# A change to a kernel

A Trainium2 kernel in Tile for eight cores. Each change is traced through the code before it is run; then its result is given, and at the end why.

## The inputs

From the reference program:

~~~python
kernel_name = 'mk_early_fusion_d1_tok_img1024_r4_8daf4b'
~~~

The reference program's inputs, by name, type and shape, before any split over the cores:

~~~text
x: bfloat16 [32, 3, 96, 96]
txt: bfloat16 [32, 32, 256]
L0_tok_ln1_g: bfloat16 [768]
L0_tok_ln1_b: bfloat16 [768]
L0_tok_W_proj: bfloat16 [768, 256]
L0_tok_b_proj: bfloat16 [256]
L0_tok_ln2_g: bfloat16 [256]
L0_tok_ln2_b: bfloat16 [256]
L0_tok_cls_token: bfloat16 [1, 1, 256]
L0_tok_pos_emb: bfloat16 [1, 37, 256]
L0_attn_q_w: bfloat16 [16, 64, 256]
L0_attn_q_b: bfloat16 [16, 1, 64]
L0_attn_k_w: bfloat16 [16, 64, 256]
L0_attn_k_b: bfloat16 [16, 1, 64]
L0_attn_v_w: bfloat16 [16, 64, 256]
L0_attn_v_b: bfloat16 [16, 1, 64]
L0_attn_l_w: bfloat16 [256, 1024]
L0_attn_l_b: bfloat16 [1, 256]
L0_ffn_w_g: bfloat16 [256, 8]
L0_ffn_c_fc: bfloat16 [8, 256, 1024]
L0_ffn_c_proj: bfloat16 [8, 1024, 256]
~~~

## The kernel

This version passes the check below.

~~~python
from contextlib import ExitStack
from concourse import bass, mybir
BF = mybir.dt.bfloat16
F32 = mybir.dt.float32
U32 = mybir.dt.uint32
ACT = mybir.ActivationFunctionType
ALU = mybir.AluOpType
AX = mybir.AxisListType
PSUM = bass.MemoryType.PSUM
D = 256
NI = 4
S = 69
H = 16
E = 8
C = 128
CAP = 690
EPS = 1e-5
GROUPS = [list(range(8))]
P = 128
T = 3
R = 92
def input_shard_spec():
    ax = ("core_a", "core_b", "hbm")
    return {"x": (ax, None, None, None), "txt": (ax, None, None)}
def kernel(tc, ins, outs):
    with ExitStack() as ctx:
        _body(tc, tc.nc, {k: t[:] for k, t in ins.items()}, outs[0][:], ctx)
def _body(tc, nc, ins, out, ctx):
    pid = nc.gpsimd.partition_id()
    cst = ctx.enter_context(tc.tile_pool(name="cst", bufs=1))
    wk = ctx.enter_context(tc.tile_pool(name="wk", bufs=3))
    ms = ctx.enter_context(ExitStack())
    pas = ctx.enter_context(ExitStack())
    pa = pas.enter_context(tc.tile_pool(name="pa", bufs=1))
    psA = ctx.enter_context(ExitStack())
    mm = psA.enter_context(tc.tile_pool(name="mm", bufs=3, space=PSUM))
    sgp = psA.enter_context(tc.tile_pool(name="sgp", bufs=2, space=PSUM))
    def pair(shape=(P, 2, 512), dt=F32):
        return mm.tile(list(shape), dt, name="pp", tag="pp")
    def bank(shape=(P, 512), dt=F32):
        return sgp.tile(list(shape), dt, name="sg", tag="sg")
    ms.enter_context(tc.manual_schedule())
    sync, act, vec, pool, pe_ = nc.sync, nc.scalar, nc.vector, nc.gpsimd, nc.tensor
    xv = ins["x"].rearrange("b c (h p) v -> c b h (p v)", p=16)
    xs = pa.tile([72, 1536], BF, name="xs")
    for c, eng in enumerate((sync, act, pool)):
        eng.dma_start(out=xs[c * 24:(c + 1) * 24, :], in_=xv[c])
    wp = pa.tile([P, 2, 3, D], BF, name="wp")
    sync.dma_start(out=wp[:], in_=ins["L0_tok_W_proj"].rearrange("(a q c) e -> q a (c e)", a=2, c=3))
    g1 = pa.tile([P, 2, 3], BF, name="g1")
    b1 = pa.tile([P, 2, 3], BF, name="b1")
    act.dma_start(out=g1[:], in_=ins["L0_tok_ln1_g"].rearrange("(a q c) -> q a c", a=2, c=3))
    act.dma_start(out=b1[:], in_=ins["L0_tok_ln1_b"].rearrange("(a q c) -> q a c", a=2, c=3))
    act.preload_act_table_set("natural_log_exp_and_others")
    ones = cst.tile([P, P], BF, name="ones")
    vec.memset(ones[:], 1.0)
    zr = cst.tile([P, 512], BF, name="zr")
    vec.memset(zr[:], 0.0)
    ident = cst.tile([P, P], BF, name="ident")
    pool.memset(ident[:], 1.0)
    pool.affine_select(out=ident[:], in_=ident[:], pattern=[[-1, P]], compare_op=ALU.is_equal, fill=0.0, base=0, channel_multiplier=1)
    def warm(n):
        ps = bank()
        for _ in range(n):
            pe_.matmul(ps[:], lhsT=ones[:], rhs=zr[:], start=True, stop=True)
    tr = pa.tile([66, 2, D], BF, name="tr")
    ta = pa.tile([66, 2, D], BF, name="ta")
    tv = ins["txt"].rearrange("(g a) j d -> a j g d", a=2)
    vec.memset(ta[:], 0.0)
    for a in range(2):
        sync.dma_start(out=tr[a * 33:a * 33 + 32], in_=tv[a])
        pool.dma_start(out=tr[a * 33 + 32:a * 33 + 33], in_=ins["L0_tok_cls_token"][0].unsqueeze(1).broadcast_to([1, 2, D]))
    for a in range(2):
        pool.dma_start(out=ta[a * 33 + 32:a * 33 + 33], in_=ins["L0_tok_pos_emb"][0, 0:1, :].unsqueeze(1).broadcast_to([1, 2, D]))
    pos = pa.tile([72, D], BF, name="pos")
    for a in range(2):
        pool.dma_start(out=pos[a * 36:(a + 1) * 36, :], in_=ins["L0_tok_pos_emb"][0, 1:37, :])
    def bload(name, src, p, n, eng):
        t = pa.tile([p, n], BF, name=name)
        eng.dma_start(out=t[:], in_=src.partition_broadcast(p))
        return t
    bp = pa.tile([1, D], BF, name="bp")
    act.dma_start(out=bp[:], in_=ins["L0_tok_b_proj"].unsqueeze(0))
    g2 = bload("g2", ins["L0_tok_ln2_g"], 72, D, act)
    b2 = bload("b2", ins["L0_tok_ln2_b"], 72, D, act)
    lb = bload("lb", ins["L0_attn_l_b"].rearrange("o d -> (o d)"), 72, D, sync)
    wqkv = []
    def wload(nm):
        t = pa.tile([P, 8, D], BF, name=f"w{nm}")
        sync.dma_start(out=t[:], in_=ins[f"L0_attn_{nm}_w"].rearrange("h p d -> (h p) d").rearrange("(m r) d -> r m d", r=P))
        wqkv.append(t)
    wload("q")
    wload("k")
    qb = pa.tile([P, 8], BF, name="qb")
    kb = pa.tile([P, 8], BF, name="kb")
    sync.dma_start(out=qb[:], in_=ins["L0_attn_q_b"].rearrange("(m a) o p -> (a o p) m", a=2))
    sync.dma_start(out=kb[:], in_=ins["L0_attn_k_b"].rearrange("(m a) o p -> (a o p) m", a=2))
    wload("v")
    vb = pa.tile([1, 1024], BF, name="vb")
    sync.dma_start(out=vb[:], in_=ins["L0_attn_v_b"].rearrange("h o p -> o (h p)"))
    wl = pa.tile([P, 2, 1024], BF, name="wl")
    sync.dma_start(out=wl[:], in_=ins["L0_attn_l_w"].rearrange("(a r) f -> r a f", r=P))
    wg = cst.tile([P, 2, E], BF, name="wg")
    sync.dma_start(out=wg[:], in_=ins["L0_ffn_w_g"].rearrange("(k p) e -> p k e", p=P))
    w1 = []
    w2 = []
    def eload(e):
        a = cst.tile([P, 2, 1024], BF, name=f"w1_{e}")
        b = cst.tile([P, 8, D], BF, name=f"w2_{e}")
        sync.dma_start(out=a[:], in_=ins["L0_ffn_c_fc"][e].rearrange("(k p) f -> p k f", p=P))
        sync.dma_start(out=b[:], in_=ins["L0_ffn_c_proj"][e].rearrange("(f p) d -> p f d", p=P))
        w1.append(a)
        w2.append(b)
    def rsqrt(dst, var, eps=EPS):
        act.activation(out=dst, in_=var, func=ACT.Ln, bias=eps)
        act.activation(out=dst, in_=dst, func=ACT.Exp, scale=-0.5)
    xT = pa.tile([P, 2, NI, 96], BF, name="xT")
    kT = pa.tile([P, 8, NI, 96], BF, name="kT")
    vec.memset(xT[:, :, :, S:96], 0.0)
    vec.memset(kT[:, :, :, S:96], 0.0)
    warm(7)
    xp = pa.tile([P, 2, 3, NI, 36], BF, name="xp")
    xq = pa.tile([P, 2, 3, NI, 36], BF, name="xq")
    xr = [pa.tile([72, 6, 8, 16], BF, name=f"xr{a}") for a in range(2)]
    wpg = pa.tile([P, 2, 3, D + 2], BF, name="wpg")
    g1f = pa.tile([P, 2, 3], F32, name="g1f")
    bb = pa.tile([P, 6, 72], BF, name="bb")
    pool.memset(wpg[:, :, :, D:D + 1], 1.0)
    pool.tensor_copy(out=g1f[:], in_=g1[:])
    pool.tensor_copy(out=bb[:], in_=b1[:].rearrange("p a c -> p (a c)").unsqueeze(2).broadcast_to([P, 6, 72]))
    def wscale(j, eng):
        a, c = divmod(j, 3)
        if eng is act:
            act.mul(out=wpg[:, a, c, 0:D], in_=wp[:, a, c, :], mul=g1f[:, a, c:c + 1])
        else:
            eng.tensor_scalar(out=wpg[:, a, c, 0:D], in0=wp[:, a, c, :], scalar1=g1f[:, a, c:c + 1], scalar2=None, op0=ALU.mult)
    psx = pair((P, 2, 1024), BF)
    for a in range(2):
        vec.tensor_copy(out=xr[a][:], in_=xs[:, a * 768:(a + 1) * 768].rearrange("p (y w q) -> p w y q", y=8, w=6))
        for w in range(6):
            pe_.transpose(psx[:, a, w * 72:(w + 1) * 72], xr[a][:, w].rearrange("p y q -> p (y q)"), ident[:72, :72])
    for a in range(2):
        pv = psx[:, a, 0:432].rearrange("p (w z h) -> p z h w", h=6, z=12)
        vec.tensor_copy(out=xp[:, a].rearrange("p c b (h w) -> p (c b) h w", w=6), in_=pv)
    for j, eng in enumerate((vec, vec, vec, vec, act, act)):
        wscale(j, eng)
    for a in range(2):
        act.activation(out=xq[:, a], in_=xp[:, a], func=ACT.Square)
    h = [pa.tile([72, D], F32, name=f"h{j}") for j in range(4)]
    st_ps = pair()
    z = pair()
    cols = lambda t, j, g: t[:, j // 3, j % 3, 2 * g:2 * g + 2, :].rearrange("p b s -> p (b s)")
    for j in range(6):
        pe_.matmul(st_ps[:72, 1, 0:D], lhsT=bb[:, j, :], rhs=wp[:, j // 3, j % 3, :], start=(j == 0), stop=False)
    pe_.matmul(st_ps[:72, 1, 0:D], lhsT=ones[0:1, :72], rhs=bp[:], start=False, stop=True)
    for j in range(6):
        pe_.matmul(st_ps[:72, 0, 0:D], lhsT=ones[:, :72], rhs=wpg[:, j // 3, j % 3, 0:D], start=(j == 0), stop=(j == 5))
    sT = pa.tile([72, 2, D], F32, name="sT")
    act.copy(out=sT[:], in_=st_ps[:72, :, 0:D])
    for g in range(2):
        for j in range(6):
            pe_.matmul(z[:72, g, 0:D + 1], lhsT=cols(xp, j, g), rhs=wpg[:, j // 3, j % 3, 0:D + 1], start=(j == 0), stop=(j == 5))
    sm = bank()
    for g in range(2):
        for j in range(6):
            pe_.matmul(sm[:72, g:g + 1], lhsT=cols(xq, j, g), rhs=ones[:, 0:1], start=(j == 0), stop=(j == 5))
    pb = pa.tile([72, D], F32, name="pb")
    ln = {}
    def stats(key, srcs):
        p, n = srcs[0].shape[0], len(srcs)
        st = wk.tile([R, n, 6], F32, name="st" + key)
        mv = wk.tile([R, n, 2], F32, name="mv" + key)
        rs = wk.tile([R, n], F32, name="rs" + key)
        for i, src in enumerate(srcs):
            vec.bn_stats(out=st[:p, i], in_=src)
        for i in range(n):
            vec.bn_aggr(out=mv[:p, i], in_=st[:p, i])
        rsqrt(rs[:p], mv[:p, :, 1])
        ln[key] = mv, rs
    def norm(key, i, src, dst):
        p = src.shape[0]
        mv, rs = ln[key]
        vec.tensor_scalar(out=dst, in0=src, scalar1=mv[:p, i, 0:1], scalar2=rs[:p, i:i + 1], op0=ALU.subtract, op1=ALU.mult)
    xh = {}
    def xhat(j, key):
        n = (72, 66)[j % 2]
        xh[j] = wk.tile([72, D], BF, name="xh", bufs=4)
        norm(key, j // 2, h[j][:n], xh[j][:n])
    def xtrans(kind):
        n = (72, 66)[kind]
        ps = bank((P, 2, 512), BF)
        for g in range(2):
            for k in range(2):
                pe_.transpose(ps[:, g, k * 72:k * 72 + n], xh[2 * g + kind][:n, k * P:(k + 1) * P], ident[:n, :n])
        for g in range(2):
            dst = xT[:, :, 2 * g:2 * g + 2, :]
            src = ps[:, g, 0:144].rearrange("p (k x) -> p k x", k=2)[:, :, 0:n].rearrange("p k (a b) -> p k a b", a=2)
            if kind == 0:
                vec.tensor_copy(out=dst[:, :, :, 1:37], in_=src)
            else:
                vec.tensor_copy(out=dst[:, :, :, 37:69], in_=src[:, :, :, 0:32])
                vec.tensor_copy(out=dst[:, :, :, 0:1], in_=src[:, :, :, 32:33])
    for g in range(2):
        pool.tensor_tensor(out=h[2 * g + 1][:66], in0=tr[:, g, :], in1=ta[:, g, :], op=ALU.add)
    pool.tensor_tensor(out=pb[:], in0=pos[:], in1=b2[:], op=ALU.add)
    stats("t", [h[1][:66], h[3][:66]])
    nm = wk.tile([72, 2], F32, name="nm")
    va = wk.tile([72, 2], F32, name="va")
    r1 = wk.tile([72, 2], F32, name="r1")
    vec.tensor_scalar(out=nm[:], in0=z[:72, :, D], scalar1=-1.0 / 768, scalar2=None, op0=ALU.mult)
    z1 = [wk.tile([72, D], F32, name=f"z1_{g}", bufs=1) for g in range(2)]
    zc = [wk.tile([72, D], F32, name=f"zc_{g}", bufs=1) for g in range(2)]
    vec.tensor_tensor(out=va[:], in0=nm[:], in1=nm[:], op=ALU.mult)
    vec.scalar_tensor_tensor(out=zc[0][:], in0=sT[:, 0, :], scalar=nm[:, 0:1], in1=z[:72, 0, 0:D], op0=ALU.mult, op1=ALU.add)
    vec.scalar_tensor_tensor(out=va[:], in0=sm[:72, 0:2], scalar=1.0 / 768, in1=va[:], op0=ALU.mult, op1=ALU.subtract)
    vec.scalar_tensor_tensor(out=zc[1][:], in0=sT[:, 0, :], scalar=nm[:, 1:2], in1=z[:72, 1, 0:D], op0=ALU.mult, op1=ALU.add)
    vec.tensor_scalar(out=va[:], in0=va[:], scalar1=0.0, scalar2=EPS, op0=ALU.max, op1=ALU.add)
    rsqrt(r1[:], va[:], 0.0)
    wT = [pa.tile([P, 2, 1024], BF, name=f"wT{i}") for i in range(3)]
    wps = {}
    def wtrans(i):
        wps[i] = pair((P, 2, 1024), BF)
        for k in range(2):
            for m in range(8):
                pe_.transpose(wps[i][:, k, m * P:(m + 1) * P], wqkv[i][:, m, k * P:(k + 1) * P], ident[:])
    def wevac(i, k, copy):
        copy(out=wT[i][:, k, :], in_=wps[i][:, k])
    wtrans(0)
    wtrans(1)
    wtrans(2)
    wevac(0, 0, act.copy)
    wevac(0, 1, act.copy)
    for g in range(2):
        vec.scalar_tensor_tensor(out=z1[g][:], in0=zc[g][:], scalar=r1[:, g:g + 1], in1=sT[:, 1, :], op0=ALU.mult, op1=ALU.add)
    stats("z", [z1[0][:], z1[1][:]])
    wevac(1, 0, act.copy)
    wevac(1, 1, act.copy)
    z2 = [wk.tile([72, D], F32, name=f"z2_{g}", bufs=1) for g in range(2)]
    for g in range(2):
        vec.scalar_tensor_tensor(out=z2[g][:], in0=z1[g][:], scalar=ln["z"][0][:72, g, 0:1], in1=g2[:], op0=ALU.subtract, op1=ALU.mult)
    for g in range(2):
        vec.scalar_tensor_tensor(out=h[2 * g][:], in0=z2[g][:], scalar=ln["z"][1][:72, g:g + 1], in1=pb[:], op0=ALU.mult, op1=ALU.add)
    stats("p", [h[0][:], h[2][:]])
    xhat(1, "t")
    xhat(3, "t")
    xhat(0, "p")
    xhat(2, "p")
    wevac(2, 0, act.copy)
    xtrans(1)
    xtrans(0)
    wevac(2, 1, vec.tensor_copy)
    hlc = cst.tile([R, T, D], F32, name="hlc")
    def put(src, row):
        n, o = src.shape[0], 0
        while o < n:
            t, p = divmod(row + o, R)
            c = min(n - o, R - p)
            sync.dma_start(out=hlc[p:p + c, t, :], in_=src[o:o + c])
            o += c
    eload(0)
    eload(1)
    for j in (1, 3, 0, 2):
        n = (72, 66)[j % 2]
        hl = pa.tile([72, D], F32, name=f"hl{j}")
        pool.tensor_tensor(out=hl[:n], in0=h[j][:n], in1=lb[:n], op=ALU.add)
        for a in range(2):
            row = (j // 2 * 2 + a) * S
            if j % 2 == 0:
                put(hl[a * 36:(a + 1) * 36], row + 1)
            else:
                put(hl[a * 33:a * 33 + 32], row + 37)
                put(hl[a * 33 + 32:a * 33 + 33], row)
    for e in range(2, E):
        eload(e)
    lT = pa.tile([P, 8, 2, P], BF, name="lT")
    qT = pa.tile([P, 8, NI, S], BF, name="qT")
    v = {}
    qb8 = pa.tile([P, 8], F32, name="qb8")
    kbf = pa.tile([P, 8], F32, name="kbf")
    pool.tensor_scalar(out=qb8[:], in0=qb[:], scalar1=0.125, scalar2=None, op0=ALU.mult)
    pool.tensor_copy(out=kbf[:], in_=kb[:])
    xTc = xT[:, :, :, 0:S]
    xTp = xT[:].rearrange("p k i s -> p k (i s)")
    def qk(m):
        ps = pair()
        for i in range(2):
            for k in range(2):
                pe_.matmul(ps[:, i, 0:NI * S], lhsT=wT[i][:, k, m * P:(m + 1) * P], rhs=xTc[:, k], start=(k == 0), stop=(k == 1))
        pv = ps[:, :, 0:NI * S].rearrange("p b (i s) -> p b i s", s=S)
        act.activation(out=qT[:, m], in_=pv[:, 0], func=ACT.Identity, bias=qb8[:, m:m + 1], scale=0.125)
        vec.tensor_scalar(out=kT[:, m, :, 0:S], in0=pv[:, 1], scalar1=kbf[:, m:m + 1], scalar2=None, op0=ALU.add)
    def vproj(t):
        for g in range(2):
            ps = bank()
            pe_.matmul(ps[:], lhsT=ones[0:1, :], rhs=vb[:, g * 512:(g + 1) * 512], start=True, stop=False)
            for k in range(2):
                pe_.matmul(ps[:], lhsT=xTp[:, k, t * P:(t + 1) * P], rhs=wT[2][:, k, g * 512:(g + 1) * 512], start=False, stop=(k == 1))
            for n, (i, p0, c) in enumerate(VPARTS[t]):
                v[t, i, g] = pa.tile([P, 512], BF, name=f"v{t}{i}{g}")
                if n == 0:
                    act.mul(out=v[t, i, g][:], in_=ps[:], mul=vmask[:, t, n:n + 1])
                else:
                    vec.tensor_scalar(out=v[t, i, g][:], in0=ps[:], scalar1=vmask[:, t, n:n + 1], scalar2=None, op0=ALU.mult)
    def ltrans():
        ps = pair((P, 2, 1024), BF)
        for k in range(2):
            for m in range(8):
                pe_.transpose(ps[:, k, m * P:(m + 1) * P], wl[:, k, m * P:(m + 1) * P], ident[:])
            act.copy(out=lT[:, :, k, :], in_=ps[:, k].rearrange("p (m r) -> p m r", m=8))
    PIECES = (((0, 0, 96, 0), (1, 0, 32, 96)),
              ((1, 32, 64, 0), (2, 0, 64, 64)),
              ((2, 64, 32, 0), (3, 0, 32, 32), (3, 32, 64, 64)))
    VPARTS = (((0, 0, 69), (1, 96, 32)), ((1, 0, 37), (2, 64, 64)), ((2, 0, 5), (3, 32, 69)))
    vmask = pa.tile([P, T, 2], F32, name="vmask")
    pool.memset(vmask[:], 1.0)
    for t in range(T):
        for n, (i, p0, c) in enumerate(VPARTS[t]):
            m = vmask[:, t, n:n + 1]
            if p0 > 0:
                pool.affine_select(out=m, in_=m, pattern=[[0, 1]], compare_op=ALU.is_ge, fill=0.0, base=-p0, channel_multiplier=1)
            if p0 + c < P:
                pool.affine_select(out=m, in_=m, pattern=[[0, 1]], compare_op=ALU.is_gt, fill=0.0, base=p0 + c, channel_multiplier=-1)
    cT = pa.tile([P, 8, NI * S], BF, name="cT")
    exs, en = {}, {}
    def scores(t, g):
        sp = pair()
        for a in range(4):
            m = g * 4 + a
            for (i, s0, n, p0) in PIECES[t]:
                for par in range(2):
                    r = slice(par * 64, par * 64 + 64)
                    pe_.matmul(sp[p0:p0 + n, par, a * S:(a + 1) * S], lhsT=kT[r, m, i, s0:s0 + n], rhs=qT[r, m, i, :], start=True, stop=True)
        spv = sp[:, :, 0:4 * S].rearrange("p b (a q) -> p b a q", q=S)
        mx = wk.tile([P, 2, 4], F32, name="mx")
        vec.tensor_reduce(out=mx[:], in_=spv, axis=AX.X, op=ALU.max)
        sd = wk.tile([P, 2, 4, S], F32, name="sd")
        vec.tensor_tensor(out=sd[:], in0=spv, in1=mx[:].unsqueeze(3).broadcast_to([P, 2, 4, S]), op=ALU.subtract)
        exs[t, g] = wk.tile([P, 2, 4, S], BF, name="ex", bufs=6)
        act.activation(out=exs[t, g][:], in_=sd[:], func=ACT.Exp)
    def sums(t, g):
        sm_ = wk.tile([P, 2, 4], F32, name="sum")
        vec.tensor_reduce(out=sm_[:], in_=exs[t, g][:], axis=AX.X, op=ALU.add)
        rc = wk.tile([P, 2, 4], F32, name="rc")
        vec.reciprocal(out=rc[:], in_=sm_[:])
        eng = vec if (t, g) == (0, 1) else pool
        en[t, g] = wk.tile([P, 2, 4, S], BF, name="en", bufs=6)
        eng.tensor_tensor(out=en[t, g][:], in0=exs[t, g][:], in1=rc[:].unsqueeze(3).broadcast_to([P, 2, 4, S]), op=ALU.mult)
    def context(i, g, copy):
        ts = [t for t in range(T) if (t, i, g) in v]
        cp = bank()
        for a in range(4):
            for t in ts:
                for par in range(2):
                    c = (2 * a + par) * 64
                    pe_.matmul(cp[par * 64:par * 64 + 64, a * S:(a + 1) * S], lhsT=v[t, i, g][:, c:c + 64], rhs=en[t, g][:, par, a, :], start=(t == ts[0]), stop=(t == ts[-1]))
        copy(out=cT[:, g * 4:(g + 1) * 4, i * S:(i + 1) * S], in_=cp[:, 0:4 * S].rearrange("p (a s) -> p a s", s=S))
    iot8 = cst.tile([R, E], F32, name="iot8")
    pool.iota(iot8[:], pattern=[[1, E]], base=0, channel_multiplier=0, allow_small_or_imprecise_dtypes=True)
    tri = cst.tile([R, R], BF, name="tri")
    trii = cst.tile([R, R], BF, name="trii")
    for t_, op_ in ((tri, ALU.is_gt), (trii, ALU.is_ge)):
        pool.memset(t_[:], 1.0)
        pool.affine_select(out=t_[:], in_=t_[:], pattern=[[1, R]], compare_op=op_, fill=0.0, base=0, channel_multiplier=-1)
    iot = cst.tile([R, C], BF, name="iot")
    pool.iota(iot[:], pattern=[[1, C]], base=1, channel_multiplier=0, allow_small_or_imprecise_dtypes=True)
    rm_all = cst.tile([R, 8, 8], F32, name="rm_all")
    pool.memset(rm_all[:], 1.0)
    pool.affine_select(out=rm_all[:], in_=rm_all[:], pattern=[[1, 8], [-1, 8]], compare_op=ALU.is_gt, fill=0.0, base=0, channel_multiplier=0)
    rmask = cst.tile([R, 8], F32, name="rmask")
    pool.tensor_copy(out=rmask[:], in_=rm_all[:, bass.ds(pid, 1), :].rearrange("p a b -> p (a b)"))
    h2 = cst.tile([R, T, D], F32, name="h2")
    x2 = cst.tile([R, T, D], BF, name="x2")
    top = cst.tile([R, T, 8], F32, name="top")
    tix = cst.tile([R, T, 8], U32, name="tix")
    mkb = cst.tile([R, T, 3, E], BF, name="mkb")
    def post1(lo, hi):
        op = pair()
        for t in range(lo, hi):
            for m in range(8):
                pe_.matmul(op[:R, t - lo, 0:D], lhsT=cT[:, m, t * R:(t + 1) * R], rhs=lT[:, m, :, :].rearrange("p a b -> p (a b)"), start=(m == 0), stop=(m == 7))
        for t in range(lo, hi):
            vec.tensor_tensor(out=h2[:, t], in0=op[:R, t - lo, 0:D], in1=hlc[:, t, :], op=ALU.add)
        stats(f"f{lo}", [h2[:, t] for t in range(lo, hi)])
    def post2(lo, hi):
        ps = pair((P, 2, 1024), BF)
        x2T = wk.tile([P, 2, 2, R], BF, name="x2T")
        lp = pair()
        lg = wk.tile([R, 2, E], F32, name="lg")
        for t in range(lo, hi):
            norm(f"f{lo}", t - lo, h2[:, t], x2[:, t])
            for k in range(2):
                pe_.transpose(ps[:, t - lo, k * R:(k + 1) * R], x2[:, t, k * P:(k + 1) * P], ident[:R, :R])
            act.copy(out=x2T[:, t - lo].rearrange("p k r -> p (k r)"), in_=ps[:, t - lo, 0:2 * R])
            for k in range(2):
                pe_.matmul(lp[:R, t - lo, 0:E], lhsT=x2T[:, t - lo, k, :], rhs=wg[:, k, :], start=(k == 0), stop=(k == 1))
        for t in range(lo, hi):
            vec.tensor_copy(out=lg[:, t - lo], in_=lp[:R, t - lo, 0:E])
            vec.max_with_indices(out_max=top[:, t], out_indices=tix[:, t], in_=lg[:, t - lo])
        n = hi - lo
        vec.tensor_tensor(out=mkb[:, lo:hi, 0:2, :], in0=iot8[:].unsqueeze(1).unsqueeze(1).broadcast_to([R, n, 2, E]), in1=tix[:, lo:hi, 0:2].unsqueeze(3).broadcast_to([R, n, 2, E]), op=ALU.is_equal)
        vec.tensor_tensor(out=mkb[:, lo:hi, 2, :], in0=mkb[:, lo:hi, 0, :], in1=mkb[:, lo:hi, 1, :], op=ALU.add)
    for m in range(4):
        qk(m)
    scores(2, 0)
    for m in range(4, 8):
        qk(m)
    scores(2, 1)
    vproj(2)
    sums(2, 0)
    scores(1, 0)
    vproj(1)
    sums(2, 1)
    scores(1, 1)
    sums(1, 0)
    context(3, 0, act.copy)
    vproj(0)
    scores(0, 0)
    sums(1, 1)
    context(3, 1, act.copy)
    context(2, 0, act.copy)
    scores(0, 1)
    ltrans()
    sums(0, 0)
    context(2, 1, act.copy)
    post1(2, 3)
    sums(0, 1)
    context(1, 0, act.copy)
    context(0, 0, act.copy)
    context(1, 1, act.copy)
    context(0, 1, vec.tensor_copy)
    post2(2, 3)
    post1(0, 2)
    post2(0, 2)
    sl = cst.tile([R, T, E], F32, name="sl")
    rks = cst.tile([R, T, 2, E], F32, name="rks")
    cn = pair()
    for b in range(T):
        pe_.matmul(cn[:, 0, 0:2 * E], lhsT=ones[:R, :P], rhs=mkb[:, b, 0:2, :].rearrange("p a e -> p (a e)"), start=(b == 0), stop=(b == T - 1))
    cnt = cst.tile([P, 2 * E], F32, name="cnt")
    act.copy(out=cnt[:], in_=cn[:, 0, 0:2 * E])
    every = cst.tile([P, 8, 2 * E], F32, name="every")
    with tc.collective(replica_groups=GROUPS, shared_outs=[every[:]], sems=1) as cc:
        (recv,) = cc.sems
        inc = cc.remote_dma_broadcast_einops(every[:], cnt[:], remote_sem=recv, repeat="R p f -> S p R f")
        cc.wait_inc(recv, inc, acquire=[every[:]])
    rkp = pair()
    rk = rkp[:R, 0, 0:T * 3 * E].rearrange("p (t a e) -> p t a e", t=T, a=3)
    for (lo, hi, tr_) in ((2, 3, trii), (0, 2, tri)):
        for t in range(T):
            for b in range(t + 1):
                pe_.matmul(rk[:, t, lo:hi, :].rearrange("p a e -> p (a e)"), lhsT=(tr_[:] if b == t else ones[:R, :R]), rhs=mkb[:, b, lo:hi, :].rearrange("p a e -> p (a e)"), start=(b == 0), stop=(b == t))
    vec.tensor_tensor(out=sl[:], in0=rk[:, :, 2, :], in1=mkb[:, :, 2, :], op=ALU.mult)
    ms.close()
    p2 = cst.tile([R, T, 2], F32, name="p2")
    pe = cst.tile([R, T], F32, name="pe")
    vec.tensor_tensor(out=pe[:], in0=top[:, :, 1], in1=top[:, :, 0], op=ALU.subtract)
    act.activation(out=pe[:], in_=pe[:], func=ACT.Exp)
    vec.tensor_scalar(out=p2[:, :, 1], in0=pe[:], scalar1=1.0, scalar2=None, op0=ALU.add)
    vec.reciprocal(out=p2[:, :, 0], in_=p2[:, :, 1])
    vec.tensor_tensor(out=p2[:, :, 1], in0=p2[:, :, 0], in1=pe[:], op=ALU.mult)
    vec.tensor_copy(out=rks[:], in_=rk[:, :, 0:2, :])
    psA.close()
    pas.close()
    ep = ctx.enter_context(tc.tile_pool(name="ep", bufs=3, reuse_waits="tile"))
    hp = ctx.enter_context(tc.tile_pool(name="hp", bufs=3, space=PSUM))
    yp = ctx.enter_context(tc.tile_pool(name="yp", bufs=3, space=PSUM))
    ap = ctx.enter_context(tc.tile_pool(name="ap", bufs=1, space=PSUM))
    acc = [ap.tile([R, 2, D], F32, name="acc0"), ap.tile([R, 1, D], F32, name="acc1")]
    pts, xsel, cws, hss, ws8 = {}, {}, {}, {}, cst.tile([C, E], F32, name="ws8")
    def dispatch(e):
        pt = ep.tile([R, T, C], BF, name="pt")
        for t in range(T):
            nc.vector.tensor_scalar(out=pt[:, t, :], in0=iot[:], scalar1=sl[:, t, e:e + 1], scalar2=None, op0=ALU.is_equal)
        dp = yp.tile([P, 2, C], F32, name="yps", tag="yps")
        for k in range(2):
            for t in range(T):
                nc.tensor.matmul(dp[:, k, :], lhsT=x2[:, t, k * P:(k + 1) * P], rhs=pt[:, t, :], start=(t == 0), stop=(t == T - 1))
        xsel[e] = ep.tile([P, 2, C], BF, name="xsel")
        nc.vector.tensor_copy(out=xsel[e][:], in_=dp[:])
        pts[e] = pt
    def transp(e):
        tp = yp.tile([C, T, R], BF, name="yps", tag="yps")
        for t in range(T):
            nc.tensor.transpose(tp[:, t, :], pts[e][:, t, :], ident[:R, :R])
        cws[e] = ep.tile([C, T, R], BF, name="cw")
        nc.vector.tensor_copy(out=cws[e][:], in_=tp[:])
    def up(e):
        hs = ep.tile([P, 8, C], BF, name="hs")
        for q in range(2):
            hps = hp.tile([P, 4, C], F32, name="hps")
            for f in range(4):
                for k in range(2):
                    nc.tensor.matmul(hps[:, f, :], lhsT=w1[e][:, k, (q * 4 + f) * P:(q * 4 + f + 1) * P], rhs=xsel[e][:, k, :], start=(k == 0), stop=(k == 1))
            nc.scalar.activation(out=hs[:, q * 4:q * 4 + 4, :], in_=hps[:], func=ACT.Gelu)
        hss[e] = hs
    def down(e):
        wsp = yp.tile([C, 1], F32, name="yps", tag="yps")
        for t in range(T):
            nc.tensor.matmul(wsp[:], lhsT=pts[e][:, t, :], rhs=wte[:, t, e:e + 1], start=(t == 0), stop=(t == T - 1))
        nc.vector.tensor_copy(out=ws8[:, e:e + 1], in_=wsp[:])
        yps = yp.tile([C, D], F32, name="yps", tag="yps")
        for f in range(8):
            nc.tensor.matmul(yps[:], lhsT=hss[e][:, f, :], rhs=w2[e][:, f, :], start=(f == 0), stop=(f == 7))
        y = ep.tile([C, D], BF, name="y")
        nc.vector.tensor_scalar(out=y[:], in0=yps[:], scalar1=ws8[:, e:e + 1], scalar2=None, op0=ALU.mult)
        for t in range(T):
            nc.tensor.matmul(acc[t // 2][:, t % 2, :], lhsT=cws[e][:, t, :], rhs=y[:], start=False, stop=(e == E - 1 and t > 0))
    dispatch(0)
    dispatch(1)
    nc.tensor.matmul(acc[0][:].rearrange("p a d -> p (a d)"), lhsT=ones[0:1, :R], rhs=zr[0:1, :], start=True, stop=False)
    nc.tensor.matmul(acc[1][:, 0, :], lhsT=ones[0:1, :R], rhs=zr[0:1, 0:D], start=True, stop=False)
    up(0)
    evw = cst.tile([R, 8, 2 * E], F32, name="evw")
    nc.vector.tensor_tensor(out=evw[:], in0=every[:R], in1=rmask[:].unsqueeze(2).broadcast_to([R, 8, 2 * E]), op=ALU.mult)
    off = cst.tile([R, 2, E], F32, name="off")
    nc.vector.tensor_reduce(out=off[:].rearrange("p a e -> p (a e)"), in_=evw[:].rearrange("p r f -> p f r"), axis=AX.X, op=ALU.add)
    tot = cst.tile([R, E], F32, name="tot")
    nc.vector.tensor_reduce(out=tot[:], in_=every[:R, :, 0:E].rearrange("p r f -> p f r"), axis=AX.X, op=ALU.add)
    nc.vector.tensor_tensor(out=off[:, 1, :], in0=off[:, 1, :], in1=tot[:], op=ALU.add)
    wt = cst.tile([R, T, 2, E], F32, name="wt")
    nc.vector.tensor_tensor(out=wt[:], in0=rks[:], in1=off[:].unsqueeze(1).broadcast_to([R, T, 2, E]), op=ALU.add)
    nc.vector.tensor_scalar(out=wt[:], in0=wt[:], scalar1=float(CAP), scalar2=None, op0=ALU.is_lt)
    for t in range(T):
        nc.vector.tensor_tensor(out=wt[:, t], in0=wt[:, t], in1=mkb[:, t, 0:2, :], op=ALU.mult)
    nc.vector.tensor_tensor(out=wt[:], in0=wt[:], in1=p2[:].unsqueeze(3).broadcast_to([R, T, 2, E]), op=ALU.mult)
    wte = cst.tile([R, T, E], BF, name="wte")
    nc.vector.tensor_tensor(out=wte[:], in0=wt[:, :, 0, :], in1=wt[:, :, 1, :], op=ALU.add)
    transp(0)
    for e in range(E):
        if e + 2 < E:
            dispatch(e + 2)
        if e + 1 < E:
            up(e + 1)
            transp(e + 1)
        down(e)
    fin = cst.tile([R, T, D], BF, name="fin")
    for t in range(T):
        nc.vector.tensor_tensor(out=fin[:, t, :], in0=acc[t // 2][:, t % 2, :], in1=h2[:, t], op=ALU.add)
    gat = ep.tile([R, 8, T * D], BF, name="gat", bufs=1)
    with tc.collective(replica_groups=GROUPS, shared_outs=[gat[:]], sems=1) as cc:
        (recv,) = cc.sems
        inc = cc.remote_dma_broadcast_einops(gat[:], fin[:].rearrange("p i d -> p (i d)"), remote_sem=recv, repeat="R p f -> S p R f")
        cc.wait_inc(recv, inc, acquire=[gat[:]])
    ov = out.rearrange("b s d -> (b s) d").rearrange("(r t p) d -> p r t d", r=8, p=R)
    gv = gat[:].rearrange("p r (t d) -> p r t d", d=D)
    for q, eng in enumerate((nc.sync, nc.scalar)):
        eng.dma_start(out=ov[:, 4 * q:4 * q + 4].rearrange("p r t d -> p (r t) d"), in_=gv[:, 4 * q:4 * q + 4].rearrange("p r t d -> p (r t) d"))
~~~

## The check

Each version is built for the chip and then run in the instruction-level simulator with its race detector on. The run must end, and the outputs must be finite and agree with the reference within bounds. A version can fail by a data race, a semaphore race, a deadlock, NaN or inf, wrong values, a read of memory that it has not written, or a refusal by the build. The simulator fills memory that was never written with NaN and refuses most reads of bytes that still belong to an earlier tile. Tile gives a tile its slot at its first write; tiles of one tag take their slots in the order in which the code first writes them, while other ready work may be reordered; a deadlock over slots is found when the kernel is built. The race detector takes semaphore waits and drains, with what follows from them, as order. Queue order serves between TensorE's matmuls and transposes, except in the row-tile case below; on another engine it does not order a compute instruction's write after an earlier compute instruction's read, whatever the distance. It also counts as data races, when nothing orders them, two engines on one PSUM bank and 32-partition quadrant, reads included; two matmuls from different row tiles of one tiling mode into one bank and quadrant; and two Pool instructions in which different Q7 cores both read or both write the same 16 partitions, the cores being counted from each operand's start partition. A wait on an engine's compute instruction covers its earlier compute instructions. Most reads of SBUF or PSUM bytes last written under another tensor's name are refused, padding included.

## Change 1, to the kernel above

~~~diff
--- before.py
+++ after.py
@@ -228,6 +228,7 @@
     wtrans(0)
     wtrans(1)
     wtrans(2)
+    warm(9)
     wevac(0, 0, act.copy)
     wevac(0, 1, act.copy)
     for g in range(2):
@@ -248,6 +249,7 @@
     wevac(2, 0, act.copy)
     xtrans(1)
     xtrans(0)
+    warm(2)
     wevac(2, 1, vec.tensor_copy)
     hlc = cst.tile([R, T, D], F32, name="hlc")
     def put(src, row):
@@ -274,7 +276,7 @@
         eload(e)
     lT = pa.tile([P, 8, 2, P], BF, name="lT")
     qT = pa.tile([P, 8, NI, S], BF, name="qT")
-    v = {}
+    v, vz = {}, {}
     qb8 = pa.tile([P, 8], F32, name="qb8")
     kbf = pa.tile([P, 8], F32, name="kbf")
     pool.tensor_scalar(out=qb8[:], in0=qb[:], scalar1=0.125, scalar2=None, op0=ALU.mult)
@@ -289,37 +291,34 @@
         pv = ps[:, :, 0:NI * S].rearrange("p b (i s) -> p b i s", s=S)
         act.activation(out=qT[:, m], in_=pv[:, 0], func=ACT.Identity, bias=qb8[:, m:m + 1], scale=0.125)
         vec.tensor_scalar(out=kT[:, m, :, 0:S], in0=pv[:, 1], scalar1=kbf[:, m:m + 1], scalar2=None, op0=ALU.add)
+    PIECES = (((0, 0, 96, 0), (1, 0, 32, 96)),
+              ((1, 32, 64, 0), (2, 0, 64, 64)),
+              ((2, 64, 32, 0), (3, 0, 32, 32), (3, 32, 64, 64)))
+    VPARTS = (((0, 0, 69), (1, 96, 32)), ((1, 0, 37), (2, 64, 64)), ((2, 0, 5), (3, 32, 69)))
+    for t in range(T):
+        for i, p0, c in VPARTS[t]:
+            if (t, i) != (0, 0):
+                vz[t, i] = pa.tile([P, 1024], BF, name=f"vz{t}{i}")
+                pool.memset(vz[t, i][:], 0.0)
     def vproj(t):
+        v[t] = pa.tile([P, 1024], BF, name=f"v{t}")
         for g in range(2):
             ps = bank()
             pe_.matmul(ps[:], lhsT=ones[0:1, :], rhs=vb[:, g * 512:(g + 1) * 512], start=True, stop=False)
             for k in range(2):
                 pe_.matmul(ps[:], lhsT=xTp[:, k, t * P:(t + 1) * P], rhs=wT[2][:, k, g * 512:(g + 1) * 512], start=False, stop=(k == 1))
-            for n, (i, p0, c) in enumerate(VPARTS[t]):
-                v[t, i, g] = pa.tile([P, 512], BF, name=f"v{t}{i}{g}")
-                if n == 0:
-                    act.mul(out=v[t, i, g][:], in_=ps[:], mul=vmask[:, t, n:n + 1])
-                else:
-                    vec.tensor_scalar(out=v[t, i, g][:], in0=ps[:], scalar1=vmask[:, t, n:n + 1], scalar2=None, op0=ALU.mult)
+            act.copy(out=v[t][:, g * 512:(g + 1) * 512], in_=ps[:])
+    def vcopy(t, g):
+        for i, p0, c in VPARTS[t]:
+            if (t, i) != (0, 0):
+                for o, n in (((32, 32), (64, 37)) if p0 == 32 else ((p0, c),)):
+                    pool.tensor_copy(out=vz[t, i][o:o + n, g * 512:(g + 1) * 512], in_=v[t][o:o + n, g * 512:(g + 1) * 512])
     def ltrans():
         ps = pair((P, 2, 1024), BF)
         for k in range(2):
             for m in range(8):
                 pe_.transpose(ps[:, k, m * P:(m + 1) * P], wl[:, k, m * P:(m + 1) * P], ident[:])
             act.copy(out=lT[:, :, k, :], in_=ps[:, k].rearrange("p (m r) -> p m r", m=8))
-    PIECES = (((0, 0, 96, 0), (1, 0, 32, 96)),
-              ((1, 32, 64, 0), (2, 0, 64, 64)),
-              ((2, 64, 32, 0), (3, 0, 32, 32), (3, 32, 64, 64)))
-    VPARTS = (((0, 0, 69), (1, 96, 32)), ((1, 0, 37), (2, 64, 64)), ((2, 0, 5), (3, 32, 69)))
-    vmask = pa.tile([P, T, 2], F32, name="vmask")
-    pool.memset(vmask[:], 1.0)
-    for t in range(T):
-        for n, (i, p0, c) in enumerate(VPARTS[t]):
-            m = vmask[:, t, n:n + 1]
-            if p0 > 0:
-                pool.affine_select(out=m, in_=m, pattern=[[0, 1]], compare_op=ALU.is_ge, fill=0.0, base=-p0, channel_multiplier=1)
-            if p0 + c < P:
-                pool.affine_select(out=m, in_=m, pattern=[[0, 1]], compare_op=ALU.is_gt, fill=0.0, base=p0 + c, channel_multiplier=-1)
     cT = pa.tile([P, 8, NI * S], BF, name="cT")
     exs, en = {}, {}
     def scores(t, g):
@@ -346,13 +345,14 @@
         en[t, g] = wk.tile([P, 2, 4, S], BF, name="en", bufs=6)
         eng.tensor_tensor(out=en[t, g][:], in0=exs[t, g][:], in1=rc[:].unsqueeze(3).broadcast_to([P, 2, 4, S]), op=ALU.mult)
     def context(i, g, copy):
-        ts = [t for t in range(T) if (t, i, g) in v]
+        ts = [t for t in range(T) if i in [q[0] for q in VPARTS[t]]]
         cp = bank()
         for a in range(4):
             for t in ts:
                 for par in range(2):
                     c = (2 * a + par) * 64
-                    pe_.matmul(cp[par * 64:par * 64 + 64, a * S:(a + 1) * S], lhsT=v[t, i, g][:, c:c + 64], rhs=en[t, g][:, par, a, :], start=(t == ts[0]), stop=(t == ts[-1]))
+                    src, n = (v[t], S) if (t, i) == (0, 0) else (vz[t, i], P)
+                    pe_.matmul(cp[par * 64:par * 64 + 64, a * S:(a + 1) * S], lhsT=src[:n, g * 512 + c:g * 512 + c + 64], rhs=en[t, g][:n, par, a, :], start=(t == ts[0]), stop=(t == ts[-1]))
         copy(out=cT[:, g * 4:(g + 1) * 4, i * S:(i + 1) * S], in_=cp[:, 0:4 * S].rearrange("p (a s) -> p a s", s=S))
     iot8 = cst.tile([R, E], F32, name="iot8")
     pool.iota(iot8[:], pattern=[[1, E]], base=0, channel_multiplier=0, allow_small_or_imprecise_dtypes=True)
@@ -373,11 +373,11 @@
     top = cst.tile([R, T, 8], F32, name="top")
     tix = cst.tile([R, T, 8], U32, name="tix")
     mkb = cst.tile([R, T, 3, E], BF, name="mkb")
-    def post1(lo, hi):
-        op = pair()
+    def proj(lo, hi, op, g):
         for t in range(lo, hi):
-            for m in range(8):
+            for m in range(g * 4, g * 4 + 4):
                 pe_.matmul(op[:R, t - lo, 0:D], lhsT=cT[:, m, t * R:(t + 1) * R], rhs=lT[:, m, :, :].rearrange("p a b -> p (a b)"), start=(m == 0), stop=(m == 7))
+    def post1(lo, hi, op):
         for t in range(lo, hi):
             vec.tensor_tensor(out=h2[:, t], in0=op[:R, t - lo, 0:D], in1=hlc[:, t, :], op=ALU.add)
         stats(f"f{lo}", [h2[:, t] for t in range(lo, hi)])
@@ -402,34 +402,46 @@
     for m in range(4):
         qk(m)
     scores(2, 0)
+    scores(1, 0)
     for m in range(4, 8):
         qk(m)
+    sums(2, 0)
+    sums(1, 0)
+    vproj(2)
+    vcopy(2, 0)
+    vproj(1)
+    vcopy(1, 0)
     scores(2, 1)
-    vproj(2)
-    sums(2, 0)
-    scores(1, 0)
-    vproj(1)
+    vcopy(2, 1)
+    vcopy(1, 1)
+    scores(1, 1)
     sums(2, 1)
-    scores(1, 1)
-    sums(1, 0)
+    vproj(0)
+    vcopy(0, 0)
+    vcopy(0, 1)
     context(3, 0, act.copy)
-    vproj(0)
     scores(0, 0)
     sums(1, 1)
+    context(2, 0, act.copy)
     context(3, 1, act.copy)
-    context(2, 0, act.copy)
     scores(0, 1)
     ltrans()
     sums(0, 0)
     context(2, 1, act.copy)
-    post1(2, 3)
+    op2 = pair()
+    proj(2, 3, op2, 0)
+    proj(2, 3, op2, 1)
     sums(0, 1)
+    post1(2, 3, op2)
     context(1, 0, act.copy)
     context(0, 0, act.copy)
+    op0 = pair()
+    proj(0, 2, op0, 0)
     context(1, 1, act.copy)
     context(0, 1, vec.tensor_copy)
+    proj(0, 2, op0, 1)
     post2(2, 3)
-    post1(0, 2)
+    post1(0, 2, op0)
     post2(0, 2)
     sl = cst.tile([R, T, E], F32, name="sl")
     rks = cst.tile([R, T, 2, E], F32, name="rks")
~~~

### Trace

1. The diff, hunk by hunk.
 - `warm(9)` after `wtrans(2)` and `warm(2)` after `xtrans(0)`: one more tile each of PSUM tag "sg" (2 slots).
 - `v, vz = {}, {}`: names only.
 - `PIECES` and `VPARTS` move up. Five `vz[t, i]` tiles [P, 1024] BF are cleared on Pool, and `v[t]` becomes [P, 1024]. `vmask` and its affine_selects go.
 - `vproj` evacuates with one `act.copy` per g. `vcopy` moves row pieces on Pool.
 - `context` takes `v[0][:69]` or `vz[t, i]`, with `en[t, g][:n]`.
 - `post1` is split into `proj(lo, hi, op, g)` and `post1(lo, hi, op)`. `op2` and `op0` come from tag "pp" (3 slots).
 - The attention sequence is reordered.

2. The warm calls. The "sg" sequence is warm(7) slot 0, `sm` slot 1, warm(9) slot 0, xtrans(1) slot 1, xtrans(0) slot 0, warm(2) slot 1. Does warm(2) wait on something behind it? It needs the vec copies of xtrans(1), written before it, and those need only transposes written earlier. No cycle. No one reads the warm banks, and `ones` and `zr` are memset at the start.

3. Space. New bytes per partition are 3*2048 + 5*2048 = 16384. Removed are 12*1024 + 32 = 12320. Growth is 4064, so a sum is due, each tile padded to 32 B.
 - `cst`: w1 and w2 65536; ones, zr, ident, wg 1568; hlc 3072; iot8, tri, trii, iot, rm_all, rmask 960; h2 and x2 4608; top, tix, mkb, sl, rks, cnt, every 1216; the tail from p2 to fin 2496. Total 79456.
 - `wk`: stats 1824; nm, va, r1 288; xh 2048; z1, zc, z2 6144; mx, sum, rc 288; sd 6624; ex and en 13440; x2T 2208; lg 192. Total 33056.
 - `pa`: the tiles other than v and vz come to 84064. With 16384 the total is 100448.
 The sum is 212960, against 224 − 16 = 208 KiB = 212992. It fits by 32 bytes, even counting late `cst` tiles that are written after `pas.close()`. The Trainium skill's SBUF page gives that limit as approximate, so a refusal stays possible but is not shown.

4. Coverage of `vz`. For t=0 the piece is (1, 96, 32). For t=1 they are (1, 0, 37) and (2, 64, 64). For t=2 they are (2, 0, 5) and (3, 32, 69), the last cut into (32, 32) and (64, 37), which covers 32..100. Image 1 owns tokens 0..31 in t=0 and 32..68 in t=1: 32 + 37 = 69. Image 2 owns 64 + 5 = 69. The remaining rows are zero from the memset, and `en` is finite there because `kT` padding is zero. The products agree with the masked form. Image 0 uses K=69 from partition 0, with `v[0]` fully written by `act.copy`. Values close.

5. Reads before writes in the new order. `context(3, 0)` needs `en[2,0]` and `vz[2,3]` columns 0..511: both precede it. `context(2, 0)` needs `en[1,0]` and `en[2,0]`: both precede. `context(3, 1)` and `context(2, 1)` need `sums(2,1)` and `sums(1,1)`: both precede. `context(1, ·)` and `context(0, ·)` follow `sums(0,1)` and `sums(0,0)`. All six `sums` are kept.

6. The split projection. `proj(2, 3, op2, ·)` reads cT columns 184..275, images 2 and 3, all four contexts done. `proj(0, 2, op0, 0)` reads columns 0..183 of m 0..3, images 0, 1, 2: contexts (0,0), (1,0), (2,0) precede. The g=1 half follows (0,1), (1,1), (2,1). Does interleaving groups clear a partial sum? The t=0 and t=1 outputs of `op0` have one bank each, and `start=(m == 0)` fires once per bank, so no.

7. "pp" slots from ltrans to post2(0,2): ltrans A, op2 B, op0 C, post2(2,3) `ps` A, `lp` B, post2(0,2) `ps` A, `lp` B. `lp` in B needs `post1(2, 3, op2)` read out, which is earlier. post2(0,2) `ps` needs `post1(0, 2, op0)`, also earlier. No deadlock.

8. Operands of `vcopy`: SBUF to SBUF on Pool, starts 0, 32, 64, 96. No PSUM operand. The piece from 32 is cut at 64, so the quadrant limits look respected. Legality closes.

9. Which Q7 cores do these copies use? Every Pool compute instruction in the unchanged code (`memset`, `tensor_tensor` on `h[...][:66]`, `hl[:n]`, `en`) starts at partition 0, so core k always serves 16k..16k+15. The new `pool.tensor_copy(out=vz[t, i][o:o + n, ...` starts at o. By the check, cores are counted from the operand's start.
 - `sums(1, 0)`: Pool writes `en[1,0]` on 128 partitions; core 2 has 32..47, core 4 has 64..79.
 - `vcopy(2, 0)`, piece (32, 32): core 0 reads and writes 32..47, core 1 has 48..63.
 - piece (64, 37): core 0 has 64..79, core 1 80..95, core 2 96..100.
 - `vcopy(1, 0)`, piece (0, 37): core 2 has 32..36. Piece (64, 64): cores 0..3 have 64..127.
 So core 2 in `sums(1,0)` and core 0 in the next copies both write 32..47, and likewise cores 4 and 0 at 64..79.

10. Does anything order them? The copy waits for `act.copy(out=v[t][:, ...` of `vproj(2)`. That needs PE matmuls on `xTp`, `wT[2]` and an "sg" slot, none of which depends on `sums(1, 0)` on Pool. No byte is shared between `en[1,0]` or `exs[1,0]` and `vz[2,3]` or `v[2]`, so tile dependencies yield no edge. Queue order does not help: the Trainium skill's GPSIMD page says consecutive Pool instructions are no barrier, since each core goes on as soon as its own share is done.

11. The memsets against the copies: core 2 clears rows 32..47 of `vz[2,3]`, core 0 later writes them. Here bytes overlap, so a tracked dependency exists, and the in-place `affine_select` on `tri`, which depends on its Pool memset, stands between. This pair may well be ordered. It does not order step 9's pair, which comes afterwards.

12. Later pairs: `vcopy(2,1)` piece (32, 32) on core 0 and `vcopy(1,1)` piece (0, 37) on core 2 share partitions 32..36, with `v[1]` already evacuated. Nothing waits between them. Then `sums(2,1)` at start 0 meets the (64, 64) copies; its wait is on vec's `rc`, which does not depend on those copies.

13. Weighing. Values, slots and accumulation hold. The space sum fits with almost nothing left, so a build refusal is the second risk. The fault that the printed lines show is Pool copies from partitions 32, 64 and 96 beside unordered Pool work from partition 0: different Q7 cores write the same 16 partitions, which the check counts as a data race. What could save it is a wait that the builder adds between such Pool instructions, which no printed line shows. The forecast is a data race, met first at `sums(1, 0)` and `vcopy(2, 0)` or at the following copies.

Verdict before the run: it fails with a data race (chance of passing: 24 in 100).

### Result

The version was refused by the build.

~~~text
ValueError: Not enough space for pool "pa" with 98.09375 kb per partition, max_allocated=0 in MemoryType.SB. There was 97.96875 kb per partition left
Pool allocated at kernel.py:43
~~~

## Trying a fix

The build gives "pa" 98.09375 kb, 100448 bytes, exactly step 3's sum; 97.96875 kb, 100320 bytes, are left, so 128 are missing. The change adds 16384 bytes for v and vz and drops 12320. Step 3 had 100480 left: printed tiles of cst and wk leave 160 bytes of the 212992 unaccounted, and what takes them is not shown. A repair must free at least 128 bytes. In stats each key is used once, yet st, mv and rs hold three slots: one apiece turns 1824 bytes into 608. That costs no reuse and leaves v and vz alone. The refusal also hid the race of steps 9 and 12: Pool copies from partitions 32, 64 and 96 use other cores than Pool work from 0, so vcopy goes to vec.

~~~diff
--- before.py
+++ after.py
@@ -169,7 +169,7 @@
     def stats(key, srcs):
         p, n = srcs[0].shape[0], len(srcs)
-        st = wk.tile([R, n, 6], F32, name="st" + key)
-        mv = wk.tile([R, n, 2], F32, name="mv" + key)
-        rs = wk.tile([R, n], F32, name="rs" + key)
+        st = wk.tile([R, n, 6], F32, name="st" + key, bufs=1)
+        mv = wk.tile([R, n, 2], F32, name="mv" + key, bufs=1)
+        rs = wk.tile([R, n], F32, name="rs" + key, bufs=1)
         for i, src in enumerate(srcs):
             vec.bn_stats(out=st[:p, i], in_=src)
@@ -313,5 +313,5 @@
             if (t, i) != (0, 0):
                 for o, n in (((32, 32), (64, 37)) if p0 == 32 else ((p0, c),)):
-                    pool.tensor_copy(out=vz[t, i][o:o + n, g * 512:(g + 1) * 512], in_=v[t][o:o + n, g * 512:(g + 1) * 512])
+                    vec.tensor_copy(out=vz[t, i][o:o + n, g * 512:(g + 1) * 512], in_=v[t][o:o + n, g * 512:(g + 1) * 512])
     def ltrans():
         ps = pair((P, 2, 1024), BF)
~~~

The wk pool shrinks by 1216 bytes, against 128 missing, so 1088 stay free. Keys t, z, p, f2 and f0 each fill their slots once, so no slot wait arises. The remaining Pool compute starts at partition 0. The vec copies have one input and legal pieces; they wait for the Pool memsets and act.copy, all earlier in the code, so no cycle appears. What remains is a fault in the reordered attention that the trace missed. Chance of passing: 87 in 100.

The patched version passed the check.

The run confirms that the space is enough and that the new order passes, in the simulator only. The patch cures the shortage. It gives up `vcopy` on Pool, and "The refusal also hid the race" is not proven: no printed run tested those copies on Pool, nor either hunk alone. The 1088 free bytes are computed, not printed. `bufs=1` on `nm`, `va` and `r1` would free 192 bytes, also enough.

## Why change 1 failed

A pool must fit whole into the space left per partition; the rule comes from the build's message. Before the change `pa` needed 96384 bytes and had 3936 spare, if the other pools stood as they do now, and the change adds no tile to `cst` or `wk`. That margin protected the earlier kernel; growth of 4064 bytes exceeds it.

On a chip. The build refuses this version, so no program exists and nothing reaches a chip.

The trace in hindsight. Step 3 went wrong at "It fits by 32 bytes". Its sum for `pa` is exact, but 208 KiB was used as an exact limit, though the step itself notes that the Trainium skill's SBUF page gives it as approximate. A 32-byte margin against such a limit should have made a build refusal the leading forecast; step 13 ranked it second, and its "The space sum fits with almost nothing left" repeats the error: the message shows 128 bytes missing.

Steps 9 to 13 put a Pool race first. The core map there is right, counted from the start partition, and different cores on the same 16 partitions are a real hazard on trn2. But step 10's claim that nothing orders the pairs, and step 12's "Nothing waits between them", are not borne out by any printed run: the first version was never built, and the patched version no longer has those Pool copies. Step 13 rightly left open a wait that the builder may add.

To carry over. When a change replaces tiles in a pool that is nearly full, add up all the open pools with padding, and treat a margin of a few dozen bytes under the Trainium skill's approximate 208 KiB as a likely refusal.
